# A change to a kernel

A Trainium2 kernel in Tile for eight cores. Each change is traced through the code before it is run; then its result is given, and at the end why.

## The inputs

From the reference program:

~~~python
kernel_name = 'mk_conv_attn_hybrid_d2_conv_nchw256_r4_57004c'
~~~

The reference program's inputs, by name, type and shape, before any split over the cores:

~~~text
x: bfloat16 [8, 64, 56, 56]
L0_conv_weight: bfloat16 [64, 576]
L1_attn_Wq: bfloat16 [64, 64]
L1_attn_bq: bfloat16 [64]
L1_attn_Wk: bfloat16 [64, 64]
L1_attn_bk: bfloat16 [64]
L1_attn_Wv: bfloat16 [64, 64]
L1_attn_bv: bfloat16 [64]
L1_ffn_gate_w: bfloat16 [64, 16]
L1_ffn_gate_b: bfloat16 [16]
L1_ffn_w1: bfloat16 [16, 64, 128]
L1_ffn_w2: bfloat16 [16, 64, 128]
L1_ffn_w3: bfloat16 [16, 128, 64]
~~~

## The kernel

This version passes the check below.

~~~python
import numpy as np
import concourse.bass as bass
from concourse import mybir
BF = mybir.dt.bfloat16
F32 = mybir.dt.float32
FH = mybir.dt.float16
I32 = mybir.dt.int32
U16 = mybir.dt.uint16
AF = mybir.ActivationFunctionType
ALU = mybir.AluOpType
AX = mybir.AxisListType
HW = 3136
NB = 7
QB = 448
NK = 25
TT_ = 112
E = 16
def input_shard_spec():
    return {"x": (("core_a", "core_b", "hbm"), None, None, None)}
def bc(ap, dim, n):
    u = ap.unsqueeze(dim)
    s = list(u.shape)
    s[dim] = n
    return u.broadcast_to(s)
def kernel(tc, ins, outs):
    nc = tc.nc
    V, S, G, P, Y = nc.vector, nc.scalar, nc.gpsimd, nc.tensor, nc.sync
    x = ins["x"][0].rearrange("c h w -> c (h w)")
    out = outs[0]
    ident_np = np.eye(128, dtype=np.float32)
    cent_np = np.zeros((128, 64), np.float32)
    cent_np[:64] = np.eye(64) - 1.0 / 64
    g4_np = np.zeros((128, 128), np.float32)
    for p in range(128):
        for m in range(128):
            if p // 4 == (m % 64) // 2:
                g4_np[p, m] = 0.25
    cf_np = np.concatenate([ident_np, g4_np], axis=1)
    cb_np = np.concatenate([ident_np, cent_np], axis=1)
    st_np = np.zeros((128, 64), np.float32)
    st_np[:64], st_np[64:] = np.eye(64), np.eye(64)
    cm_np = np.zeros((128, 65), np.float32)
    cm_np[:64, 0:64] = cent_np[:64]
    cm_np[:64, 64] = 1.0 / 64
    cb_np = np.concatenate([cb_np, st_np, cm_np], axis=1)
    cf_d = nc.inline_tensor(cf_np, name="cf_const")
    cb_d = nc.inline_tensor(cb_np, name="cb_const")
    ch_np, CH = consts16()
    ch_d = nc.inline_tensor(ch_np, name="ch_const")
    cr_np = np.zeros((128, 135), np.float32)
    for p in range(112):
        cr_np[p, p % 16:128:16] = 1
        cr_np[p, 128 + p // 16] = 1
    cr_d = nc.inline_tensor(cr_np, name="cr_const")
    from contextlib import ExitStack
    with ExitStack() as st:
        cst = st.enter_context(tc.sbuf_pool(name="cst", bufs=1))
        big = st.enter_context(tc.sbuf_pool(name="big", bufs=1))
        wk = st.enter_context(tc.sbuf_pool(name="wk", bufs=2))
        pS = st.enter_context(tc.psum_pool(name="ps_s", bufs=2))
        pU = st.enter_context(tc.psum_pool(name="ps_u", bufs=1))
        pM = st.enter_context(tc.psum_pool(name="ps_m", bufs=1))
        free, held = ["m0", "m1", "m2"], {}
        def bank(name, hold=False):
            tag = free.pop(0)
            tl = (pU if tag == "U" else pM).tile([128, 512], F32, name=name, tag=tag)
            if hold:
                held[id(tl)] = (tag, tl)
            else:
                free.append(tag)
            return tl
        def drop(tl):
            free.append(held.pop(id(tl))[0])
        def bank2(name):
            return pS.tile([128, 2, 512], F32, name=name, tag="sp")
        pst = ExitStack()
        pro = pst.enter_context(tc.sbuf_pool(name="pro", bufs=1))
        x128 = pro.tile([128, 1568], BF, name="x128")
        Y.dma_start(out=x128[:], in_=x.rearrange("c (t f) -> (c t) f", t=2))
        xr = big.tile([128, HW], BF, name="xr")
        cf = cst.tile([128, 256], F32, name="cf")
        G.dma_start(out=cf[:], in_=cf_d[:, :])
        cb = cst.tile([128, 321], BF, name="cb")
        G.dma_start(out=cb[:], in_=cb_d[:, :])
        cw = cst.tile([64, 576], BF, name="cw")
        S.dma_start(out=cw[:], in_=ins["L0_conv_weight"][:, :])
        identf, g4 = cf[:, 0:128], cf[:, 128:256]
        ident, cent = cb[:, 0:128], cb[0:64, 128:192]
        stk = cb[:, 192:256]
        centm = cb[0:64, 256:321]
        qkv = cst.tile([64, 3, 64], BF, name="qkv")
        for i, n in enumerate(("Wq", "Wk", "Wv")):
            Y.dma_start(out=qkv[:, i, :], in_=ins["L1_attn_" + n][:, :])
        bqv = cst.tile([64, 1], BF, name="bqv")
        Y.dma_start(out=bqv[:], in_=ins["L1_attn_bq"][:].unsqueeze(1))
        S.dma_start(out=xr[0:64, :], in_=x)
        Y.dma_start(out=xr[64:128, :], in_=x)
        warm = cst.tile([128, 512], BF, name="warm")
        V.memset(warm[:], 0.0)
        onesf = cst.tile([128, 1], F32, name="onesf")
        G.memset(onesf[:], 1.0)
        eps5 = cst.tile([128, 1], F32, name="eps5")
        G.memset(eps5[:], 1e-5)
        sq0 = cst.tile([128, 1], F32, name="sq0")
        S.activation(sq0[:], eps5[:], AF.Sqrt)
        xp = pro.tile([128, 58, 58], FH, name="xp")
        G.memset(xp[0:64, 0, :], 0.0)
        G.memset(xp[0:64, 57, :], 0.0)
        G.memset(xp[64:128, 56:58, :], 0.0)
        G.memset(xp[:, :, 0:1], 0.0)
        G.memset(xp[:, :, 57:58], 0.0)
        tT = big.tile([64, HW], FH, name="tT")
        xaug = big.tile([128, NK, 64], FH, name="xaug")
        G.memset(xaug[:, :, 63:64], 1.0)
        kT = big.tile([128, HW], FH, name="kT")
        qT = big.tile([128, HW], FH, name="qT")
        lq = cst.tile([64, 2, 64], FH, name="lq")
        waug = cst.tile([128, 66], F32, name="waug")
        wmn = cst.tile([128, 1], F32, name="wmn")
        G.memset(waug[:], 0.0)
        ch = cst.tile([128, ch_np.shape[1]], FH, name="ch")
        cr = cst.tile([128, 135], F32, name="cr")
        gw = cst.tile([128, E], BF, name="gw")
        gb = cst.tile([128, E], BF, name="gb")
        wpad = cst.tile([128, 2, E, 256], BF, name="wpad")
        w3d = cst.tile([128, E, 2, 64], BF, name="w3d")
        K = {n: ch[0:p_, o_:o_ + w_] for n, (p_, o_, w_) in CH.items()}
        PEe = mybir.EngineType.PE
        ms = ExitStack()
        ms.enter_context(tc.manual_schedule(engines={PEe, mybir.EngineType.Activation}))
        def heat(n, rhs):
            for _ in range(n):
                P.matmul(wb[:], warm[:, 0:128], rhs, start=True, stop=True)
        bst = cst.tile([128, 4, 6], F32, name="bst")
        for i in range(4):
            V.bn_stats(bst[:, i, :], x128[:, i * 392:(i + 1) * 392])
        mv = cst.tile([128, 2], F32, name="mv")
        V.bn_aggr(mv[:], bst[:].rearrange("p a b -> p (a b)"))
        V.scalar_tensor_tensor(mv[:, 1:2], mv[:, 0:1], mv[:, 0:1], mv[:, 1:2], op0=ALU.mult, op1=ALU.add)
        wb = bank("warm")
        heat(8, warm[:])
        cps = bank("cps")[:].bitcast(BF).rearrange("p (k o) -> p k o", o=64)
        cwv = cw[:].rearrange("o (c t) -> o c t", t=9)
        for kw in range(3):
            P.transpose(cps[0:64, kw, :], cwv[:, :, kw], ident[0:64, 0:64])
            P.transpose(cps[0:64, 3 + kw, :], cwv[:, :, 6 + kw], ident[0:64, 0:64])
            P.transpose(cps[64:128, kw, :], cwv[:, :, 3 + kw], ident[0:64, 0:64])
        gps = bank("gps")
        P.matmul(gps[:, 0:2], g4, mv[:], start=True, stop=True)
        cwt = cst.tile([128, 6, 64], BF, name="cwt")
        S.copy(cwt[0:64, :, :], cps[0:64, 0:6, :])
        S.copy(cwt[64:128, 0:3, :], cps[64:128, 0:3, :])
        gs = cst.tile([128, 2], F32, name="gs")
        V.tensor_copy(gs[:], gps[:, 0:2])
        gv = cst.tile([128, 4], F32, name="gv")
        V.scalar_tensor_tensor(gv[:, 0:1], gs[:, 0:1], gs[:, 0:1], gs[:, 1:2], op0=ALU.mult, op1=ALU.subtract)
        S.activation(gv[:, 1:2], gv[:, 0:1], AF.Sqrt, bias=eps5[:], scale=-1.0)
        V.reciprocal(gv[:, 2:3], gv[:, 1:2])
        V.scalar_tensor_tensor(gv[:, 3:4], gs[:, 0:1], -1.0, gv[:, 2:3], op0=ALU.mult, op1=ALU.mult)
        heat(7, xr[:, 0:512])
        xr3 = xr[:].rearrange("p (h w) -> p h w", h=56)
        cuts = [0, 17, 33, 49, 56]
        for s_ in range(4):
            lo, hi = cuts[s_], cuts[s_ + 1]
            V.tensor_scalar(xp[0:64, 1 + lo:1 + hi, 1:57], xr3[0:64, lo:hi], gv[0:64, 2:3], gv[0:64, 3:4], op0=ALU.mult, op1=ALU.add)
            if s_ < 2:
                S.activation(xp[64:128, lo:hi, 1:57], xr3[64:128, lo:hi], AF.Identity, scale=gv[64:128, 2:3], bias=gv[64:128, 3:4])
            else:
                V.tensor_scalar(xp[64:128, lo:hi, 1:57], xr3[64:128, lo:hi], gv[64:128, 2:3], gv[64:128, 3:4], op0=ALU.mult, op1=ALU.add)
        wqa = cst.tile([64, 64], F32, name="wqa")
        wka = cst.tile([64, 64], F32, name="wka")
        wva = cst.tile([64, 64], F32, name="wva")
        for dst, i in ((wqa, 0), (wka, 1), (wva, 2)):
            G.tensor_tensor(dst[:], qkv[:, i, :], qkv[:, i, 63:64].broadcast_to([64, 64]), op=ALU.subtract)
        G.tensor_copy(wqa[:, 63:64], bqv[:])
        wp = pU.tile([128, 512], F32, name="wp", tag="U")
        gm = [cst.tile([64, 64], F32, name=f"gm{i}") for i in range(4)]
        bnd = cst.tile([64, 2], F32, name="bnd")
        g4s = cst.tile([64, 64], F32, name="g4s")
        cv = cst.tile([64, 1], F32, name="cv")
        fl = cst.tile([1, 4], F32, name="fl")
        fli = cst.tile([1, 1], I32, name="fli")
        def bound():
            P.matmul(wp[0:64, 0:64], wqa[:], wka[:], start=True, stop=True)
            P.matmul(wp[0:64, 64:128], qkv[:, 0, :], qkv[:, 1, :], start=True, stop=True)
            P.matmul(wp[0:64, 320:321], qkv[:, 1, :], bqv[:], start=True, stop=True)
            V.tensor_scalar(lq[:], bc(wp[0:64, 0:64], 1, 2), 0.125, None, op0=ALU.mult)
            V.tensor_scalar(gm[0][:], wp[0:64, 64:128], 0.125, None, op0=ALU.mult)
            yield
            for i in range(3):
                P.matmul(wp[0:64, 128 + 64 * i:192 + 64 * i], gm[i][:], gm[i][:], start=True, stop=True)
                V.tensor_copy(gm[i + 1][:], wp[0:64, 128 + 64 * i:192 + 64 * i])
                yield
            V.tensor_tensor(g4s[:], gm[3][:], gm[3][:], op=ALU.mult)
            V.tensor_reduce(bnd[:, 0:1], g4s[:], axis=AX.X, op=ALU.add)
            V.tensor_scalar(cv[:], wp[0:64, 320:321], 0.125, None, op0=ALU.mult)
            V.tensor_tensor(bnd[:, 1:2], cv[:], cv[:], op=ALU.mult)
            yield
            P.matmul(wp[0:1, 322:324], onesf[0:64, :], bnd[:], start=True, stop=True)
            V.tensor_scalar(fl[:, 0:1], wp[0:1, 322:323], 0.0281, None, op0=ALU.is_le)
            V.tensor_scalar(fl[:, 1:2], wp[0:1, 323:324], 5.2, None, op0=ALU.is_le)
            V.tensor_tensor(fl[:, 2:3], fl[:, 0:1], fl[:, 1:2], op=ALU.mult)
            V.tensor_copy(fli[:], fl[:, 2:3])
            yield
            for g in range(2):
                P.matmul(wp[g * 64:(g + 1) * 64, 324:388], wva[:], identf[0:64, 0:64], start=True, stop=True)
            V.tensor_copy(waug[0:63, 0:64], wp[0:63, 324:388])
            V.tensor_copy(waug[64:127, 0:64], wp[64:127, 324:388])
            for g in (63, 127):
                G.dma_start(out=waug[g:g + 1, 0:64], in_=ins["L1_attn_bv"][:].unsqueeze(0))
                Y.dma_start(out=waug[g:g + 1, 64:65], in_=cf[0:1, 0:1])
        bnd_ = bound()
        ngs = [2, 2, 2, 1]
        kks = [[(7 * s_ + i, 128 if 7 * s_ + i < 24 else 64) for i in range(7 if s_ < 3 else 4)] for s_ in range(4)]
        cpt, xct, kpt, vst = {}, {}, {}, {}
        def conv(s_):
            cp = cpt[s_] = bank("cp") if s_ < 3 else bank2("cp")[:, 0, :]
            for k in range(6):
                for g in range(ngs[s_]):
                    b = 2 * s_ + g
                    o = cp[g * 64:(g + 1) * 64, 0:QB]
                    if k < 3:
                        P.matmul(o, cwt[:, k, :], xp[:, 8 * b:8 * b + 8, k:k + 56], start=(k == 0), stop=False)
                    else:
                        P.matmul(o, cwt[0:64, k, :], xp[0:64, 8 * b + 2:8 * b + 10, k - 3:k - 3 + 56], start=False, stop=(k == 5))
            for g in range(ngs[s_]):
                b = 2 * s_ + g
                if g == 0:
                    V.tensor_copy(tT[:, b * QB:(b + 1) * QB], cp[0:64, 0:QB])
                else:
                    S.copy(tT[:, b * QB:(b + 1) * QB], cp[64:128, 0:QB])
        def center(s_):
            xct[s_] = bank("xc")[:, 0:QB].rearrange("p (i c) -> p i c", c=64)
            for i, (k, m) in enumerate(kks[s_]):
                P.matmul(xct[s_][0:m, i, :], xr[0:64, k * 128:k * 128 + m], cent, start=True, stop=False)
                P.matmul(xct[s_][0:m, i, :], tT[:, k * 128:k * 128 + m], cent, start=False, stop=True)
        def spans(s_):
            return [(0, 7, 128)] if s_ < 3 else [(0, 3, 128), (3, 4, 64)]
        def norm_a(s_):
            vst[s_] = wk.tile([128, 3, 7], F32, name="vs")
            sq = wk.tile([128, 7, 64], F32, name="sq")
            for i0, i1, m in spans(s_):
                S.activation(sq[0:m, i0:i1, :], xct[s_][0:m, i0:i1, :], AF.Square)
                V.tensor_reduce(vst[s_][0:m, 0, i0:i1], sq[0:m, i0:i1, :], axis=AX.X, op=ALU.add)
        def norm_b(s_):
            vs = vst[s_]
            for i0, i1, m in spans(s_):
                S.activation(vs[0:m, 1, i0:i1], vs[0:m, 0, i0:i1], AF.Sqrt, bias=eps5[0:m, :], scale=1.0 / 64)
                V.reciprocal(vs[0:m, 2, i0:i1], vs[0:m, 1, i0:i1])
                V.tensor_tensor(xaug[0:m, 7 * s_ + i0:7 * s_ + i1, 0:63], xct[s_][0:m, i0:i1, 0:63],
                                bc(vs[0:m, 2, i0:i1], 2, 63), op=ALU.mult)
        def keys(s_):
            kp = bank2("kp")
            for i, (k, m) in enumerate(kks[s_]):
                for g in range(2):
                    P.matmul(kp[g * 64:(g + 1) * 64, i // 4, (i % 4) * 128:(i % 4) * 128 + m], xaug[0:m, k, :], ident[0:m, 0:m], start=True, stop=True)
            c0 = 896 * s_
            c1 = 512 if s_ < 3 else QB
            V.tensor_copy(kT[:, c0:c0 + c1], kp[:, 0, 0:c1])
            if s_ < 3:
                S.copy(kT[:, c0 + 512:c0 + 896], kp[:, 1, 0:384])
        def query(s_):
            qp = bank2("qp")
            for g in range(ngs[s_]):
                b = 2 * s_ + g
                P.matmul(qp[:, g, 0:QB], lq[:].rearrange('c t d -> c (t d)'), kT[0:64, b * QB:(b + 1) * QB], start=True, stop=True)
                if g == 0 or s_ < 2:
                    S.copy(qT[:, b * QB:(b + 1) * QB], qp[:, g, 0:QB])
                else:
                    V.tensor_copy(qT[:, b * QB:(b + 1) * QB], qp[:, g, 0:QB])
        def loads():
            G.memset(wpad[64:128, 0, :, :], 0.0)
            wz = G.memset(wpad[0:64, 1, :, :], 0.0)
            with tc.issue_after(getattr(wz, "ins", wz)):
                G.dma_start(out=ch[:], in_=ch_d[:, :])
                G.dma_start(out=cr[:], in_=cr_d[:, :])
            V.tensor_copy(wpad[0:64, 0, 0, 0:256:128], gv[0:64, 2:4])
            V.tensor_copy(wpad[64:128, 1, 0, 0:256:128], gv[64:128, 2:4])
            V.tensor_copy(w3d[:, 0, :, 0], gv[:, 2:4])
            Y.dma_start(out=gw[0:64, :], in_=ins["L1_ffn_gate_w"][:, :])
            Y.dma_start(out=gw[64:128, :], in_=ins["L1_ffn_gate_w"][:, :])
            Y.dma_start(out=gb[:], in_=ins["L1_ffn_gate_b"][:].partition_broadcast(128))
            for g in range(2):
                for j, n in enumerate(("w1", "w2")):
                    Y.dma_start(out=wpad[g * 64:(g + 1) * 64, g, :, j * 128:(j + 1) * 128],
                                in_=ins["L1_ffn_" + n][:, :, :].rearrange("e c h -> c e h"))
            for g in range(2):
                Y.dma_start(out=w3d[:, :, g, :], in_=ins["L1_ffn_w3"][:, :, :].rearrange("e h o -> h e o"))
        nx = lambda: next(bnd_, None)
        conv(0); nx()
        conv(1); nx()
        center(0); norm_a(0)
        conv(2); norm_b(0); loads(); nx()
        center(1); norm_a(1)
        conv(3); nx()
        norm_b(1)
        keys(0)
        center(2); norm_a(2); nx()
        query(0)
        norm_b(2)
        keys(1)
        center(3); norm_a(3); nx()
        query(1)
        norm_b(3)
        S.activation(sq0[0:64, :], vst[3][0:64, 1, 3:4], AF.Exp)
        keys(2); nx()
        query(2)
        keys(3)
        query(3)
        safe = nc.values_load(fli[0:1, 0:1], min_val=0, max_val=1)
        ms.close()
        def row_max(k0, m):
            qs = lambda p1: qT[0:p1, bass.ds(k0, m)]
            mx = wk.tile([128, NB], F32, name="mx")
            for b in range(NB):
                rp = bank("rp")[:, 0:QB]
                P.matmul(rp[0:m], qs(64), kT[0:64, b * QB:(b + 1) * QB], start=True, stop=True)
                V.tensor_reduce(mx[0:m, b:b + 1], rp[0:m], axis=AX.X, op=ALU.max)
            nm = wk.tile([128, 128], FH, name="nm")
            V.memset(nm[:], 0.0)
            for c in (63, 127):
                V.tensor_reduce(nm[0:m, c:c + 1], mx[0:m, :], axis=AX.X, op=ALU.max, negate=True)
            rq = bank("rq")
            P.matmul(rq[:, 0:m], nm[0:m, :], ident[0:m, 0:m], start=True, stop=True)
            V.tensor_tensor(qs(128), qs(128), rq[:, 0:m], op=ALU.add)
        with tc.If(safe == 0):
            with tc.For_i(0, 24, 1) as k_:
                row_max(k_ * 128, 128)
            row_max(24 * 128, 64)
        V.tensor_reduce(wmn[:], waug[:, 0:64], axis=AX.X, op=ALU.add)
        V.tensor_scalar(waug[:, 65:66], wmn[:], 1.0 / 64, None, op0=ALU.mult)
        V.tensor_scalar(waug[:, 0:64], waug[:, 0:64], waug[:, 65:66], None, op0=ALU.subtract)
        pst.close()
        oall = big.tile([64, HW], BF, name="oall")
        every = big.tile([64, 8, HW], BF, name="every")
        ov = out[:, :, :, :].rearrange("b c h w -> c b (h w)")
        clock = [0]
        def publish(q0, n, last):
            e_ = every[:, :, q0:q0 + n]
            while clock[0]:
                yield 0.3
            clock[0] = 1
            with tc.collective(replica_groups=[list(range(8))], shared_outs=[e_], sems=1) as cc:
                (recv,) = cc.sems
                cc.remote_dma_broadcast_einops(e_, oall[:, q0:q0 + n], remote_sem=recv, repeat="R p f -> S p R f")
                if not last:
                    yield 4.0
                cc.wait_inc(recv, 16, acquire=[e_])
            clock[0] = 0
            Y.dma_start(out=ov[:, :, q0:q0 + n], in_=e_)
        with tc.sbuf_pool(name="ex", bufs=6) as exp_pool, tc.sbuf_pool(name="sbp", bufs=2) as sbp:
            queue, att, live = [], [True], []
            now = [0.0]
            def mm(o, lhsT, rhs, dyn=False, **kw):
                n = 1
                for d_ in o.shape[1:]:
                    n *= d_
                now[0] += 0.11 if dyn else 0.02 + n * (0.00045 if att[0] else 0.0006)
                P.matmul(o, lhsT, rhs, **kw)
            dve = [0.0]
            class Paced:
                def __getattr__(self, name):
                    f = getattr(nc.vector, name)
                    def call(*a, **kw):
                        n = 0
                        for ap in a[:2]:
                            if hasattr(ap, "shape"):
                                m_ = 1
                                for d_ in ap.shape[1:]:
                                    m_ *= d_
                                n = max(n, m_)
                        dve[0] = max(dve[0], now[0]) + 0.08 + n * 0.00105
                        return f(*a, **kw)
                    return call
            V = Paced()
            def step(ent):
                try:
                    ent[1] = now[0] + (next(ent[0]) or 0.0)
                except StopIteration:
                    queue.remove(ent)
            def tick():
                for ent in list(queue):
                    if ent[1] <= now[0] + 0.05 and dve[0] <= now[0] + 0.8:
                        step(ent)
            def drain():
                while queue:
                    ready = [e_ for e_ in queue if e_[1] <= now[0] + 0.01]
                    if not ready:
                        now[0] = min(e_[1] for e_ in queue)
                        continue
                    for ent in ready:
                        for _ in range(ent[2]):
                            if ent in queue and ent[1] <= now[0] + 0.01:
                                step(ent)
            units = [(b, k) for b in range(NB) for k in range(13)]
            U_, ub_ = {}, {}
            pend, live_u = [], [None]
            def scores(b, kp_):
                n = 2 if kp_ < 12 else 1
                m = 128 if kp_ < 12 else 64
                sp = bank2("sp")
                for a in range(n):
                    k = 2 * kp_ + a
                    P.matmul(sp[0:m, a, 0:QB], kT[a * 64:(a + 1) * 64, k * 128:k * 128 + m],
                             qT[a * 64:(a + 1) * 64, b * QB:(b + 1) * QB], start=True, stop=True)
                return sp
            def expo(kp_, sp):
                n = 2 if kp_ < 12 else 1
                m = 128 if kp_ < 12 else 64
                pe = exp_pool.tile([128, 2, QB], BF, name="pe")
                S.activation(pe[0:m, 0:n, :], sp[0:m, 0:n, 0:QB], AF.Exp)
                return pe
            def av(b, kp_, pe):
                if kp_ == 0:
                    U_[b] = pU.tile([128, 512], F32, name="U", tag="U")
                n = 2 if kp_ < 12 else 1
                m = 128 if kp_ < 12 else 64
                for a in range(n):
                    k = 2 * kp_ + a
                    P.matmul(U_[b][a * 64:(a + 1) * 64, 0:QB], xaug[0:m, k, :], pe[0:m, a, :],
                             start=(k < 2), stop=(k >= 23))
                live_u[0] = b if kp_ < 12 else None
                if kp_ == 12:
                    ub_[b] = wk.tile([128, QB], F32, name="ub")
                    V.tensor_copy(ub_[b][:], U_[b][:, 0:QB])
                    done(b)
            def post(b, sb, off):
                ub = ub_[b]
                yield 1.2
                ob = bank("O")
                O = ob[0:TT_, 0:264].rearrange("p (i d) -> p i d", i=4)
                for i in range(4):
                    mm(O[:, i, :], ub[:, i * TT_:(i + 1) * TT_], waug[:], start=True, stop=True)
                tkb = bank("tk")
                tk = tkb[0:TT_, 0:260].rearrange("p (i d) -> p i d", i=4)
                for i in range(4):
                    k = 4 * b + i
                    mm(tk[:, i, :], xr[0:64, k * TT_:(k + 1) * TT_], centm, start=True, stop=False)
                    mm(tk[:, i, :], tT[:, k * TT_:(k + 1) * TT_], centm, start=False, stop=True)
                rd = wk.tile([TT_, 4], F32, name="rd")
                V.reciprocal(rd[:], O[:, :, 64])
                t2 = wk.tile([TT_, 4, 64], F32, name="t2", bufs=3)
                V.tensor_tensor(t2[:], O[:, :, 0:64], bc(rd[:], 2, 64), op=ALU.mult)
                m2 = wk.tile([TT_, 4], F32, name="m2")
                V.tensor_tensor(m2[:], O[:, :, 65], rd[:], op=ALU.mult)
                V.tensor_tensor(t2[:], t2[:], tk[:, :, 0:64], op=ALU.add)
                V.tensor_tensor(m2[:], m2[:], tk[:, :, 64], op=ALU.add)
                xn = wk.tile([TT_, 4, 2, 64], BF, name="xn")
                V.tensor_copy(xn[:, :, 0, :], t2[:])
                V.tensor_tensor(xn[:, :, 1, :], t2[:], xn[:, :, 0, :], op=ALU.subtract)
                yield 1.4
                sq = wk.tile([TT_, 4, 64], F32, name="sq2")
                S.activation(sq[:], t2[:], AF.Square, scale=0.125)
                yield 0.8
                while len(free) < 2:
                    yield 0.3
                xlp = bank("xlp", True)
                for i in range(4):
                    mm(xlp[:, i * TT_:(i + 1) * TT_], xn[:, i, :, :].rearrange("p a c -> p (a c)"), ident[0:TT_, 0:TT_], start=True, stop=True)
                G.tensor_tensor(sb["t2b"][:, off:off + 4, :], t2[:], bc(m2[:], 2, 64), op=ALU.add)
                v2 = wk.tile([TT_, 4], F32, name="v2")
                V.tensor_reduce(v2[:], sq[:], axis=AX.X, op=ALU.add)
                rs = rsqrt(V, G, wk, v2[:], 1e-5, TT_, 4)
                xh = wk.tile([TT_, 4, 64], FH, name="xh")
                G.tensor_tensor(xh[:], t2[:], bc(rs[:], 2, 64), op=ALU.mult)
                yield 0.5
                xTl = wk.tile([128, QB], BF, name="xTl")
                S.copy(xTl[:], xlp[:, 0:QB])
                drop(xlp)
                yield 1.2
                lb = bank("lp")
                lp = lb[0:TT_, 0:64].rearrange("p (i e) -> p i e", i=4)
                for i in range(4):
                    mm(lp[:, i, :], xTl[:, i * TT_:(i + 1) * TT_], gw[:], start=True, stop=True)
                lg = wk.tile([TT_, 4, E], F32, name="lg")
                V.tensor_tensor(lg[:], lp, bc(rs[:], 2, E), op=ALU.mult)
                V.tensor_tensor(lg[:], lg[:], bc(gb[0:TT_, :], 1, 4), op=ALU.add)
                for i in range(4):
                    V.max(sb["m8"][:, off + i, :], lg[:, i, :])
                yield 0.5
                for i in range(4):
                    V.max_index(sb["mi"][:, off + i, :], sb["m8"][:, off + i, :], lg[:, i, :])
                sb["posts"] += 1
                yield 2.0
                xtp = bank("xtp")
                for i in range(4):
                    for g in range(2):
                        mm(xtp[g * 64:(g + 1) * 64, i * TT_:(i + 1) * TT_], xh[:, i, :], ident[0:TT_, 0:TT_], start=True, stop=True)
                V.tensor_copy(sb["xT"][:, off * TT_:(off + 4) * TT_], xtp[:, 0:QB])
            def experts(sb, nt, q0):
                while sb["posts"] < sb["nb"] or sum(live) > 1:
                    yield 0.3
                live.append(1)
                yield 0.6
                nch = sb["nch"]
                hc = nch // 2
                fcol = sb["fcol"]
                rcol = sb["rcol"]
                t = lambda nm, sh, dt_=F32: sbp.tile(sh, dt_, name=nm)
                ef = t("ef", [TT_, 2, nt])
                V.tensor_copy(ef[:], sb["mi"][:, :, 0:2].rearrange("p i r -> p r i"))
                dl = t("dl", [TT_, 2, nt])
                V.tensor_tensor(dl[:, 0, :], sb["m8"][:, :, 1], sb["m8"][:, :, 0], op=ALU.subtract)
                oh = t("oh", [TT_, 2, nt, E], FH)
                io16 = K["io64"][0:TT_, 0:E].unsqueeze(1).unsqueeze(1).broadcast_to([TT_, 2, nt, E])
                V.tensor_tensor(oh[:], io16, bc(ef[:], 3, E), op=ALU.is_equal)
                m12 = t("m12", [TT_, nt, E], FH)
                V.tensor_tensor(m12[:], oh[:, 0], oh[:, 1], op=ALU.add)
                yield 1.3
                S.activation(dl[:, 1, :], dl[:, 0, :], AF.Tanh, scale=0.5)
                d16 = t("d16", [TT_, 2, nt], FH)
                V.tensor_scalar(d16[:, 0, :], dl[:, 1, :], -0.25, 0.25, op0=ALU.mult, op1=ALU.add)
                V.tensor_scalar(d16[:, 1, :], dl[:, 1, :], 0.25, 0.25, op0=ALU.mult, op1=ALU.add)
                cb_ = bank("cnt")
                for i in range(nt):
                    mm(cb_[0:E, 0:1], m12[:, i, :], K["ones"][0:TT_, 0:1], start=(i == 0), stop=(i == nt - 1))
                yield 0.5
                ct = t("ct", [E, 1])
                V.tensor_copy(ct[:], cb_[0:E, 0:1])
                cc_ = t("cc_", [E, 14])
                V.tensor_scalar(cc_[:], K["th"][0:E, 0:14], ct[:, 0:1], None, op0=ALU.is_lt)
                ce = t("ce", [E, 2])
                V.tensor_reduce(ce[:, 0:1], cc_[:], axis=AX.X, op=ALU.add)
                ceb = t("ceb", [E, 128], FH)
                V.tensor_scalar(ceb[:], K["ones"][0:E, :], ce[:, 0:1], None, op0=ALU.mult)
                yield 1.2
                while len(free) < 2:
                    yield 0.3
                rb = bank("rank", True)
                rp = rb[0:TT_, 0:nt * E]
                m12f = m12[:].rearrange("p i e -> p (i e)")
                mm(rp, K["tri"], m12f, start=True, stop=False, skip_group_check=True)
                for d_ in range(1, nt):
                    mm(rb[0:TT_, d_ * E:nt * E], K["ones"][0:TT_, 0:TT_], m12f[:, 0:(nt - d_) * E], start=False, stop=False, skip_group_check=True)
                mm(rp, ceb[:, 0:TT_], K["su64"][:, 0:nt * E], start=False, stop=True, skip_group_check=True)
                ib = bank("incl")
                mm(ib[0:E, 0:1], K["ui"], ceb[:, 0:1], start=True, stop=True)
                V.tensor_copy(ce[:, 1:2], ib[0:E, 0:1])
                gm_ = t("gm_", [E, 48], FH)
                V.tensor_scalar(gm_[:, 0:nch], K["io64"][0:E, 0:nch], ce[:, 1:2], None, op0=ALU.is_ge)
                yield 0.6
                tm = t("tm", [TT_, 2, nt, E])
                V.tensor_tensor(tm[:], oh[:], bc(rp.rearrange("p (i e) -> p i e", i=nt), 1, 2), op=ALU.mult)
                drop(rb)
                pos = t("pos", [TT_, 2, nt])
                V.tensor_reduce(pos[:], tm[:], axis=AX.X, op=ALU.add)
                yield 0.8
                ib = bank("cnum")
                mm(ib[0:1, 64:64 + nch], K["ones"][0:E, 0:1], gm_[:, 0:nch], start=True, stop=True, skip_group_check=True)
                eid = t("eid", [1, 48], I32)
                V.tensor_scalar(eid[:, 0:nch], ib[0:1, 64:64 + nch], 15.0, 0.0, op0=ALU.min, op1=ALU.max)
                pi = t("pi", [TT_, 3, 2 * nt], I32)
                V.tensor_copy(pi[:, 0, :], pos[:].rearrange("p r i -> p (r i)"))
                V.tensor_scalar(pi[:, 1, :], pi[:, 0, :], 63, None, op0=ALU.bitwise_and)
                V.tensor_scalar(pi[:, 2, :], pi[:, 0, :], 6, None, op0=ALU.arith_shift_right)
                pf = t("pf", [TT_, 2, 2 * nt])
                V.tensor_copy(pf[:], pi[:, 1:3, :])
                ne = 2 * nt
                yield 0.7
                A = t("A", [TT_, ne, 64], FH)
                for r in range(2):
                    if r:
                        yield 0.6
                    V.tensor_tensor(A[:, r * nt:(r + 1) * nt, :], bc(K["io64"][0:TT_, :], 1, nt), bc(pf[:, 0, r * nt:(r + 1) * nt], 2, 64), op=ALU.is_equal)
                yield 0.6
                B = t("B", [TT_, ne, 48], FH)
                V.tensor_tensor(B[:, :, 0:nch], bc(K["io64"][0:TT_, 0:nch], 1, ne), bc(pf[:, 1, :], 2, nch), op=ALU.is_equal)
                tk = K["tok"][0:TT_, 0:nt].unsqueeze(1).unsqueeze(3).broadcast_to([TT_, 2, nt, nch])
                (G if att[0] else V).tensor_tensor(B[:, :, 0:nch].rearrange("p (r i) n -> p r i n", r=2), B[:, :, 0:nch].rearrange("p (r i) n -> p r i n", r=2), tk, op=ALU.mult)
                R = t("R", [TT_, 2, nt, 7])
                V.tensor_tensor(R[:], bc(pos[:], 3, 7), cr[0:TT_, 128:135].unsqueeze(1).unsqueeze(1).broadcast_to([TT_, 2, nt, 7]), op=ALU.mult)
                yield 3.0 if nt > 4 else 2.0
                tb = bank("tokp")
                for j in range(ne):
                    mm(tb[0:64, 0:nch], A[:, j, :], B[:, j, 0:nch], start=(j == 0), stop=(j == ne - 1))
                tks = t("tks", [64, 48], FH)
                V.memset(tks[:, nch:48], 0.0)
                V.tensor_copy(tks[:, 0:nch], tb[0:64, 0:nch])
                yield 0.9
                fb = bank("fidx")
                fv = fb[:, 0:192].rearrange("p (n a) -> p a n", a=4)
                for a in range(4):
                    mm(fv[:, a, :], K["rep"][:, a * 128:(a + 1) * 128], tks[:], start=True, stop=True)
                fi = t("fi", [128, fcol], U16)
                V.tensor_copy(fi[0:64, :], fb[0:64, 0:fcol])
                V.tensor_copy(fi[64:128, :], fb[64:128, hc * 4:hc * 4 + fcol])
                rbk = bank("ridx")
                mm(rbk[:, 0:ne * 7], cr[0:TT_, 0:128], R[:].rearrange("p r i c -> p (r i c)"), start=True, stop=True)
                ri = t("ri", [128, rcol], U16)
                V.memset(ri[:, nt * 7:rcol], 0)
                V.tensor_copy(ri[0:64, 0:nt * 7], rbk[0:64, 0:nt * 7])
                V.tensor_copy(ri[64:128, 0:nt * 7], rbk[64:128, nt * 7:ne * 7])
                xg = t("xg", [128, fcol * 16], BF)
                for c in range(0, fcol, 60):
                    w = min(60, fcol - c)
                    G.indirect_copy(xg[:, c * 16:(c + w) * 16], sb["xT"][:, :], fi[:, c:c + w], i_know_this_is_slow=True)
                db = bank("dTp")
                mm(db[0:ne, 0:TT_], d16[:].rearrange("p r i -> p (r i)"), ident[0:TT_, 0:TT_], start=True, stop=True)
                dT = t("dT", [ne, TT_], FH)
                V.tensor_copy(dT[:], db[0:ne, 0:TT_])
                yield 4.0 if nt > 4 else 3.0
                ys = t("ys", [128, nch * 64], BF)
                def up(c0, n):
                    if att[0]:
                        while len(free) < 2:
                            yield 0.3
                        hb = bank("h", True)
                        hv = hb[:].rearrange("p (a n) -> p a n", a=2)
                    else:
                        hb = hv = bank2("h")
                    for c in range(c0, c0 + n):
                        if (c - c0) % 4 == 0:
                            m = min(4, c0 + n - c)
                            _, ev = nc.values_load_multi_w_load_instructions(
                                eid[0:1, c:c + m], engines=[PEe], min_val=0, max_val=15,
                                skip_runtime_bounds_check_because="clamped to [0, 15] by the vector engine when it is written")
                            evs.extend(ev)
                        j = c - c0
                        x0 = (c % hc) * 64
                        for a in range(2):
                            mm(hv[:, a, j * 64:(j + 1) * 64],
                                     wpad[:, c // hc, bass.ds(evs[c], 1), a * 128:(a + 1) * 128].rearrange("p e h -> p (e h)"),
                                     xg[:, x0:x0 + 64], dyn=True, start=True, stop=True)
                        if j % 2 == 1:
                            yield 0
                    hd.append((hv, c0, n, id(hb) in held, hb))
                def mid():
                    hv, c0, n, tanh, hb = hd.pop(0)
                    w = n * 64
                    h_ = wk.tile([128, 512], BF, name="h_", bufs=5)
                    th = wk.tile([128, 512], BF, name="th")
                    if tanh:
                        S.activation(th[:, 0:w], hv[:, 0, 0:w], AF.Tanh, scale=0.5)
                        u = wk.tile([128, 256], BF, name="u")
                        V.scalar_tensor_tensor(u[:, 0:w], th[:, 0:w], 1.0, hv[:, 0, 0:w], op0=ALU.add, op1=ALU.mult)
                        V.tensor_tensor(h_[:, 0:w], u[:, 0:w], hv[:, 1, 0:w], op=ALU.mult)
                        drop(hb)
                    else:
                        S.activation(th[:, 0:w], hv[:, 0, 0:w], AF.Silu)
                        V.scalar_tensor_tensor(h_[:, 0:w], th[:, 0:w], 2.0, hv[:, 1, 0:w], op0=ALU.mult, op1=ALU.mult)
                    md.append((h_, c0, n))
                def down():
                    yb = bank("yb")
                    first, tot = md[0][1], 0
                    while md and tot + md[0][2] <= 8:
                        h_, c0, n = md.pop(0)
                        for j in range(n):
                            mm(yb[:, tot * 64:(tot + 1) * 64], w3d[:, bass.ds(evs[c0 + j], 1), :, :].rearrange("p e a o -> p (e a o)"),
                                     h_[:, j * 64:(j + 1) * 64], dyn=True, start=True, stop=True)
                            tot += 1
                    if att[0]:
                        V.tensor_copy(ys[:, first * 64:(first + tot) * 64], yb[:, 0:tot * 64])
                    else:
                        S.copy(ys[:, first * 64:(first + tot) * 64], yb[:, 0:tot * 64])
                hd, md, evs = [], [], []
                c0 = 0
                while c0 < nch or hd or md:
                    if md and (sum(m_[2] for m_ in md) > 8 or len(md) > 2 or c0 >= nch and not hd):
                        down()
                    if hd:
                        mid()
                    if c0 < nch:
                        n = min(4 if att[0] else 8, nch - c0)
                        yield from up(c0, n)
                        c0 += n
                    else:
                        yield 1.7
                yr = t("yr", [128, rcol * 16], BF)
                G.indirect_copy(yr[:], ys[:], ri[:], i_know_this_is_slow=True)
                yield 4.5 if nt > 4 else 2.4
                for h in range(nt // 4):
                    dbb = bank("dB")
                    for i in range(4):
                        k = 4 * h + i
                        mm(dbb[:, i * TT_:(i + 1) * TT_], K["sel%d" % nt][:, k * 128:(k + 1) * 128], dT[:], start=True, stop=True)
                    yd = wk.tile([128, QB], BF, name="yd")
                    V.tensor_tensor(yd[:], yr[:, h * QB:(h + 1) * QB], dbb[:, 0:QB], op=ALU.mult)
                    yield 1.0
                    fo = bank("fo")
                    mm(fo[0:64, 0:QB], stk, yd[:], start=True, stop=False, skip_group_check=True)
                    for i in range(4):
                        mm(fo[0:64, i * TT_:(i + 1) * TT_], sb["t2b"][:, 4 * h + i, :], ident[0:TT_, 0:TT_], start=False, stop=(i == 3), skip_group_check=True)
                    V.tensor_copy(oall[:, q0 + h * QB:q0 + (h + 1) * QB], fo[0:64, 0:QB])
                    yield 0
                live.pop()
                last = sb["last"] == NB - 1
                if not last:
                    yield 2.0
                yield from publish(q0, nt * TT_, last)
            def dense(sb, q0):
                while sb["posts"] < 1:
                    yield 0.3
                yield 0.6
                t = lambda nm, sh, dt_=F32: sbp.tile(sh, dt_, name=nm + "_d", bufs=1)
                ef = t("ef", [TT_, 2, 4])
                V.tensor_copy(ef[:], sb["mi"][:, :, 0:2].rearrange("p i r -> p r i"))
                dl = t("dl", [TT_, 2, 4])
                V.tensor_tensor(dl[:, 0, :], sb["m8"][:, :, 1], sb["m8"][:, :, 0], op=ALU.subtract)
                oh = t("oh", [TT_, 2, 4, E], FH)
                io16 = K["io64"][0:TT_, 0:E].unsqueeze(1).unsqueeze(1).broadcast_to([TT_, 2, 4, E])
                V.tensor_tensor(oh[:], io16, bc(ef[:], 3, E), op=ALU.is_equal)
                yield 1.0
                S.activation(dl[:, 1, :], dl[:, 0, :], AF.Tanh, scale=0.5)
                dd = t("dd", [TT_, 2, 4], FH)
                V.tensor_scalar(dd[:, 0, :], dl[:, 1, :], -0.5, 0.5, op0=ALU.mult, op1=ALU.add)
                V.tensor_scalar(dd[:, 1, :], dl[:, 1, :], 0.5, 0.5, op0=ALU.mult, op1=ALU.add)
                V.tensor_tensor(oh[:], oh[:], bc(dd[:], 3, E), op=ALU.mult)
                D = t("D", [TT_, 4, E], FH)
                V.tensor_tensor(D[:], oh[:, 0], oh[:, 1], op=ALU.add)
                yield 1.4
                db = bank("dps")
                for i in range(4):
                    mm(db[0:E, i * TT_:(i + 1) * TT_], D[:, i, :], ident[0:TT_, 0:TT_], start=True, stop=True)
                dT = t("dT", [128, QB], FH)
                G.memset(dT[:], 0.0)
                V.tensor_copy(dT[0:E, :], db[0:E, 0:QB])
                yield 0.8
                while att[0] or dlock[0] or len(free) < 3:
                    yield 0.3
                dlock[0] = 1
                acc = bank("acc", True)
                xT = sb["xT"]
                xd_, sl_, hh_ = {}, {}, {}
                for j in range(11):
                    if j < 8:
                        dbb = bank("dBd")
                        mm(dbb[:, 0:QB], sele[:, j * 128:(j + 1) * 128], dT[:], start=True, stop=True)
                        xd_[j] = exp_pool.tile([128, 2, QB], BF, name="xd", tag="pe")
                        V.tensor_tensor(xd_[j][:, 0, :], xT[:, :], dbb[:, 0:QB], op=ALU.mult)
                        h1 = bank2("h1")
                        for g in range(2):
                            mm(h1[:, g, 0:QB], wpad[g * 64:(g + 1) * 64, g, 2 * j + g, 0:128], xT[g * 64:(g + 1) * 64, :], start=True, stop=True)
                        sl_[j] = exp_pool.tile([128, 2, QB], BF, name="sl", tag="pe")
                        S.activation(sl_[j][:], h1[:, :, 0:QB], AF.Silu)
                    if 1 <= j < 9:
                        i = j - 1
                        hh_[i] = exp_pool.tile([128, 2, QB], BF, name="hh", tag="pe")
                        for g in range(2):
                            h2 = bank("h2")
                            mm(h2[:, 0:QB], wpad[g * 64:(g + 1) * 64, g, 2 * i + g, 128:256], xd_[i][g * 64:(g + 1) * 64, 0, :], start=True, stop=True)
                            V.tensor_tensor(hh_[i][:, g, :], sl_[i][:, g, :], h2[:, 0:QB], op=ALU.mult)
                    if 2 <= j < 10:
                        i = j - 2
                        for g in range(2):
                            mm(acc[g * 64:(g + 1) * 64, 0:QB], w3d[:, 2 * i + g, 0, :], hh_[i][:, g, :], start=(i == 0), stop=(i == 7))
                    for _ in range(6 if j >= 2 else 0):
                        mm(acc[:, QB:512], warm[:, 0:128], warm[:, 0:64], start=False, stop=False, skip_group_check=True)
                    yield 0.4
                yd = wk.tile([128, QB], BF, name="yd")
                S.copy(yd[:], acc[:, 0:QB])
                drop(acc)
                dlock[0] = 0
                yield 0.8
                fo = bank("fo")
                mm(fo[0:64, 0:QB], stk, yd[:], start=True, stop=False, skip_group_check=True)
                for i in range(4):
                    mm(fo[0:64, i * TT_:(i + 1) * TT_], sb["t2b"][:, i, :], ident[0:TT_, 0:TT_], start=False, stop=(i == 3), skip_group_check=True)
                V.tensor_copy(oall[:, q0:q0 + QB], fo[0:64, 0:QB])
                last = sb["last"] == NB - 1
                if not last:
                    yield 2.0
                yield from publish(q0, QB, last)
            dlock = [0]
            sele = ch[:, CH["sele"][1]:CH["sele"][1] + 1024]
            sbs, plan = {}, [(0, 1), (1, 2), (3, 2), (5, 1), (6, 1)]
            for b0, nb in plan:
                nt = 4 * nb
                N = nt * TT_
                nch = (2 * N + 16 * 63) // 64
                nch += nch % 2
                sb = dict(nch=nch, fcol=-(-nch * 2 // 3) * 3, rcol=-(-nt * 7 // 3) * 3, nt=nt, b0=b0, nb=nb, posts=0, last=b0 + nb - 1,
                          t2b=sbp.tile([TT_, nt, 64], BF, name="t2b", bufs=4), xT=sbp.tile([128, N], BF, name="xT", bufs=4),
                          m8=sbp.tile([TT_, nt, 8], F32, name="m8", bufs=4), mi=sbp.tile([TT_, nt, 8], mybir.dt.uint32, name="mi", bufs=4))
                for b in range(b0, b0 + nb):
                    sbs[b] = sb
            def pend_av():
                n = 0
                while pend and n < 4 and (n == 0 or pend[0][0] == b0_):
                    b0_ = pend[0][0]
                    av(*pend.pop(0))
                    n += 1
            def done(b):
                sb = sbs[b]
                queue.append([post(b, sb, 4 * (b - sb["b0"])), now[0], 1])
                if b == sb["last"]:
                    g_ = dense(sb, sb["b0"] * QB) if b >= 5 else experts(sb, sb["nt"], sb["b0"] * QB)
                    queue.append([g_, now[0], 1 if b >= 5 else 3])
            with tc.manual_schedule(engines={PEe, mybir.EngineType.Activation}):
                for i in range(0, len(units), 2):
                    t0 = now[0]
                    cur = [(b, k, scores(b, k)) for b, k in units[i:i + 2]]
                    cur = [(b, k, expo(k, sp)) for b, k, sp in cur]
                    now[0] += 0.6
                    tick()
                    pend_av()
                    if live_u[0] is not None:
                        for _ in range(5):
                            P.matmul(U_[live_u[0]][:, QB:512], warm[:, 0:128], warm[:, 0:64], start=False, stop=False, skip_group_check=True)
                    now[0] = max(now[0] + 0.6, t0 + 0.9)
                    pend.extend(cur)
                    tick()
                    now[0] = max(now[0], t0 + 1.75)
                while pend:
                    pend_av()
                att[0] = False
                free.insert(0, "U")
                drain()
def consts16():
    parts, table, col = [], {}, 0
    def add(name, arr):
        nonlocal col
        full = np.zeros((128, arr.shape[1]), np.float32)
        full[:arr.shape[0]] = arr
        parts.append(full)
        table[name] = (arr.shape[0], col, arr.shape[1])
        col += arr.shape[1]
    k, m = np.arange(112)[:, None], np.arange(112)[None]
    add("tri", (k < m).astype(np.float32))
    add("ones", np.ones((128, 128), np.float32))
    k, m = np.arange(16)[:, None], np.arange(16)[None]
    add("ui", (k <= m).astype(np.float32))
    add("su64", np.tile(64.0 * (k < m), (1, 8)))
    rep = np.zeros((64, 4, 128), np.float32)
    for a in range(4):
        for q in range(128):
            rep[16 * a + q % 16, a, q] = 1
    add("rep", rep.reshape(64, 512))
    add("io64", np.tile(np.arange(64, dtype=np.float32), (128, 1)))
    add("tok", np.arange(112)[:, None] + 112.0 * np.arange(8)[None])
    add("th", np.tile(64.0 * np.arange(14), (128, 1)))
    for nt in (4, 8):
        sel = np.zeros((2 * nt, nt, 128), np.float32)
        for r in range(2):
            for i in range(nt):
                sel[r * nt + i, i, r * 64:(r + 1) * 64] = 1
        add("sel%d" % nt, sel.reshape(2 * nt, nt * 128))
    sele = np.zeros((16, 8, 128), np.float32)
    for j in range(8):
        sele[2 * j, j, 0:64] = 1
        sele[2 * j + 1, j, 64:128] = 1
    add("sele", sele.reshape(16, 1024))
    return np.concatenate(parts, axis=1), table
def rsqrt(V, G, pool, var, eps, p, n):
    v = pool.tile([p, n], F32, name="rs_v")
    V.tensor_scalar(v[:], var, eps, None, op0=ALU.add)
    hi = pool.tile([p, n], I32, name="rs_i")
    V.tensor_scalar(hi[:], v[:].bitcast(I32), 1, None, op0=ALU.arith_shift_right)
    y = pool.tile([p, n], F32, name="rs_y")
    V.tensor_scalar(y[:].bitcast(I32), hi[:], -1.0, float(0x5F3759DF), op0=ALU.mult, op1=ALU.add)
    w = pool.tile([p, n], F32, name="rs_w")
    V.tensor_scalar(w[:], v[:], -0.5, None, op0=ALU.mult)
    a = pool.tile([p, n], F32, name="rs_a")
    for _ in range(2):
        V.tensor_tensor(a[:], y[:], y[:], op=ALU.mult)
        V.tensor_tensor(a[:], a[:], w[:], op=ALU.mult)
        V.scalar_tensor_tensor(y[:], a[:], 1.5, y[:], op0=ALU.add, op1=ALU.mult)
    return y
~~~

## The check

Each version is built for the chip and then run in the instruction-level simulator with its race detector on. The run must end, and the outputs must be finite and agree with the reference within bounds. A version can fail by a data race, a semaphore race, a deadlock, NaN or inf, wrong values, a read of memory that it has not written, or a refusal by the build. The simulator fills memory that was never written with NaN and refuses most reads of bytes that still belong to an earlier tile. Tile gives a tile its slot at its first write; tiles of one tag take their slots in the order in which the code first writes them, while other ready work may be reordered; a deadlock over slots is found when the kernel is built.

## Change 1, to the kernel above

~~~diff
--- before.py
+++ after.py
@@ -762,7 +762,7 @@
                 yield from publish(q0, QB, last)
             dlock = [0]
             sele = ch[:, CH["sele"][1]:CH["sele"][1] + 1024]
-            sbs, plan = {}, [(0, 1), (1, 2), (3, 2), (5, 1), (6, 1)]
+            sbs, plan = {}, [(0, 1), (1, 1), (2, 2), (4, 1), (5, 1), (6, 1)]
             for b0, nb in plan:
                 nt = 4 * nb
                 N = nt * TT_
~~~

### Trace

1. The diff has one hunk, in `plan`. `(1, 2), (3, 2)` becomes `(1, 1), (2, 2), (4, 1)`. There are now six `sb` groups instead of five. The `experts` groups go from three (nt 4, 8, 8) to four (4, 4, 8, 4), and the `dense` groups stay b=5 and b=6. Touched: tags `t2b`, `xT`, `m8`, `mi` (bufs=4), the `sbp` tiles (bufs=2), `h_` (bufs=5), the banks m0-m2, tag `sp` (two slots of two banks), and the publishes (five become six).

2. Shapes. For nt=4: N=448, nch=(896+1008)//64=29, made 30; fcol=60, rcol=30. Group (0,1) already has these. For nt=8: nch=43, made 44, as (1,2) had. `off` is `4 * (b - sb["b0"])`: 0 for b=1, 2, 4 and 4 for b=3. Every q0 range is covered once: 0, 448, 896 (896 wide), 1792, 2240, 2688. No tag's maximum size grows. Values and space close.

3. Do six groups on four slots block? b=5 takes the slots of b=0, and b=6 those of b=1. The last reader of b=1's `t2b` is the `fo` matmul in its `experts`. `post(6)` writes `t2b` on G, and its own PE work does not read that. With about two ticks per attention pass, b=1's experts end near pass 41 of 46, before `post(6)`. This closes on the estimate.

4. Do the `sbp` tiles rotate safely? `sum(live) > 1` lets two experts run. e0 and e1 have equal size and e0 starts first, so e2 follows e0. e3 follows e1. The two-slot rotation holds.

5. Can `h_` exceed five? Under attention, `md` alternates between 2 and 3 entries per expert, so 3+3 would overflow. e0's uploads run near passes 22-29 and e1's near 28-35. e1 first holds three around its fourth upload, when e0 is already emptying. No six appear on this estimate.

6. Publishes: `while clock[0]` admits one collective at a time, each with its own `sems=1`, over a disjoint `every` range. A sixth one changes nothing there.

7. The `sp` tag in the drain. Once `att[0] = False`, `up` runs `hb = hv = bank2("h")`, unheld, for eight chunks with a yield every two. `mid()` reads it only after `up` ends, and the next `up` starts in the same step. So an expert in its upload loop always carries one live `sp` tile across yields. `dense` meanwhile does `h1 = bank2("h1")` for j=0..7. Its gate is `att[0] or dlock[0] or len(free) < 3`, and an unheld `sp` tile never lowers `len(free)`. Are there ever three users for two slots?

8. Old plan: done(b) falls near passes 7, 13, 20, 26, 33, 39, 46, and a post takes about 4.5 passes. The b=1,2 expert starts near 25 and uploads near 36-47, mostly in attention banks. The b=3,4 expert uploads in the drain. One `h` plus one `h1` fits two slots.

9. New plan: e2 (b=2,3) has its posts near pass 31 but waits for e0 to pop `live`, near 35. Its preamble is about eleven passes, so its uploads start near 46, at the drain. e3 (b=4) waits for e1's pop near 41 and enters its uploads early in the drain. `dense(5)` has its posts by about 44 and enters its loop as soon as `att[0]` is false; `dense(6)` follows. Two experts and a dense loop now share the drain.

10. What follows if both experts are mid-upload when an `h1` is traced? Both slots belong to `h` tiles. Their releases need later `mm(hv...)` matmuls and `mid`'s `AF.Silu`. PE and Activation are under `manual_schedule`, so these stay behind `h1` and its `AF.Silu` in code order. `h1` waits for a slot, and the slot waits for instructions queued behind `h1`. That is a cycle, found at the build.

11. Is the overlap certain? e2 uploads about six chunks a drain round (three steps), so 44 chunks take about eight rounds. e3's remaining preamble takes about five or six, and `dense(5)` reaches j=7 near round eight. The windows meet by a small margin, on estimated pacing.

12. Ranking: the slot cycle on `sp` comes first, likely but not certain because the tick counts are hand estimates. No value, space or never-written fault was found. If the windows miss, the version should pass; the riskiest access would still be `h1`, saved only by `mid` freeing a slot in time. The forecast is a deadlock.

Verdict before the run: it deadlocks (chance of passing: 42 in 100).

### Result

The version deadlocked.

~~~text
concourse.bass_interp.DeadlockException: Deadlock detected!
Tile dT_d_3330 (needed by I-3331, InstMemset from kernel.py::715) is waiting for a slot of tag 'dT_d' (without tag= or offset=, a tile's tag is its name) of pool 'sbp' (bufs=1); all of that tag's slots are held by dT_d_2968.
Tile h2_3374 (needed by I-3375, InstMatmult from kernel.py::359) is waiting for a slot of tag 'm1' of pool 'ps_m' (bufs=1); all of that tag's slots are held by dps_3325.
If the tiles on a line above must be live at the same time, raise bufs= for their tag or give some of them another tag.
Core 0, ins I-3332, InstTensorCopy from kernel.py::373 deadlocked waiting for instruction I-3331, InstMemset from kernel.py::715 to complete in instruction I-3332
Core 0, ins I-3376, InstTensorTensor from kernel.py::373 deadlocked waiting for instruction I-3375, InstMatmult from kernel.py::359 to complete in instruction I-3376
Core 0, ins I-3377, InstMatmult from kernel.py::359 deadlocked waiting for instruction I-3375, InstMatmult from kernel.py::359 to start in instruction I-3377
Core 0, ins I-3378, InstMatmult from kernel.py::359 deadlocked waiting for instruction I-3377, InstMatmult from kernel.py::359 to start in instruction I-3378
Core 0, ins I-3381, InstMatmult from kernel.py::359 deadlocked waiting for instruction I-3378, InstMatmult from /op
~~~

## Trying a fix

The message, cut at its end, names a cycle over `dT_d`, not `sp`. `dense(6)` puts `dps_3325` in bank `m1`; only the copy into its `dT` empties it. That copy (I-3332) waits for memset I-3331, which waits for the single `dT_d` slot, held by `dT_d_2968` of `dense(5)`. There `dT` is read by the `dBd` matmul in each of j=0..7. `h2_3374`, likely of that loop, needs `m1`; later `dBd` reads stand behind it in PE order. `dlock` guards the loop, not the earlier `dT`. The line `(2, 2), (4, 1)` leaves more expert work for the drain, so the two dense groups overlap. Each needs its own `dT`: two slots suffice for b=5 and b=6. The other `_d` tiles are not kept into the loop. Sharing tag `sq` pays for the space.

~~~diff
--- before.py
+++ after.py
@@ -450,5 +450,5 @@
                 V.tensor_tensor(xn[:, :, 1, :], t2[:], xn[:, :, 0, :], op=ALU.subtract)
                 yield 1.4
-                sq = wk.tile([TT_, 4, 64], F32, name="sq2")
+                sq = wk.tile([TT_, 4, 64], F32, name="sq2", tag="sq")
                 S.activation(sq[:], t2[:], AF.Square, scale=0.125)
                 yield 0.8
@@ -712,5 +712,5 @@
                 for i in range(4):
                     mm(db[0:E, i * TT_:(i + 1) * TT_], D[:, i, :], ident[0:TT_, 0:TT_], start=True, stop=True)
-                dT = t("dT", [128, QB], FH)
+                dT = sbp.tile([128, QB], FH, name="dT_d", bufs=2)
                 G.memset(dT[:], 0.0)
                 V.tensor_copy(dT[0:E, :], db[0:E, 0:QB])
~~~

With two `dT_d` slots the memset of `dense(6)` waits for nothing in `dense(5)`, so `dps` leaves `m1`. The slot adds 896 bytes per partition; sharing `sq` returns 2048, and the prologue's `sq` tiles are finished by then. The traced order is unchanged, and PE already reached `h2_3374`. What remains is a hidden fault further on: two `h` tiles beside `h1` on `sp`, or three `yd` on two slots. That is possible but less likely than passing. Chance of passing: 70 in 100.

The patched version passed the check.

The pass confirms that a second `dT_d` slot cures the fault for the check; the patched version was not run on a chip. The change stays whole, and what is given up is one more slot of 896 bytes per partition. A need for the space that sharing tag `sq` returns is unproven, and the sharing makes `sq2` rotate with the prologue's tiles. Drawing `dps` behind the `dlock` gate, together with its matmuls, the memset and the copy, is another place to mend, untested; moving the memset and the copy alone would leave `dps` in its unheld bank through the loop.

## Why change 1 failed

Tile makes the first write of a tile only once its tag has a free slot, and `t` in `dense` sets `bufs=1`. `bank` without `hold` returns its tag to `free` at once, so a later draw can meet a bank whose reader has not run; PE order is manual, so what stands behind that draw waits too. These lines also stand in the passing kernel. There, likely, the old plan's pacing kept the second `dps` clear of such a loop. That more expert work in the drain is what brought them together is inferred; the message shows only that they met.

On a chip. The build stops while the instructions are being ordered, so no program exists and nothing reaches a chip.

The trace in hindsight. The forecast of a deadlock was right, its cause wrong. Steps 7 to 10 blame tag `sp`; the message names `dT_d` and m1. The patched version keeps the new plan and `bank2` as they were and passes, so the `sp` cycle did not arise; the overlap of two experts and a dense loop in step 9 is unproved.

Step 1, "the `sbp` tiles (bufs=2)", is false for `dense`: its `t` says `bufs=1`, and two generators share it. Step 12, "the slot cycle on `sp` comes first", is false. Its "If the windows miss, the version should pass" leaves out the `dT_d` cycle, and the blocked matmul was `h2`, not `h1`.

The shapes in step 2 recount correctly: nch 30 and 44, fcol 60 and rcol 30 for nt=4. Steps 3, 5, 8, 9 and 11 rest on pass estimates. The pass settles the doubts about `h_` and the four-slot tags for this plan.

To carry over. When a change to a work plan alters the pacing of interleaved generators, check every `bufs=1` tile they share. Ask whether the second writer's wait can keep an unheld PSUM bank occupied that the first generator needs, in a manually ordered queue, before its last read.
